# A change to a kernel

A Trainium2 kernel in Tile. Each change is traced through the code before it is run; then its result is given, and at the end why.

## The inputs

From the reference program:

~~~python
kernel_name = 'mk_adj_preln_d2_adj_512_d2737d'
def setup_inputs(seed: int = 0):
    np.random.seed(seed)
    _w = jnp.asarray
    def _rec_inputs():
        import jax
        import jax.numpy as jnp
        _gk = jax.random.key(seed)
        x = 7.22e-05 + 1 * jax.random.normal(jax.random.fold_in(_gk, 1), (64, 256, 512), jnp.float32)
        _a = jax.random.bernoulli(jax.random.fold_in(_gk, 2), 0.03125, (256, 256))
        _af = _a.astype(jnp.float32)
        adj = _af
        return x, adj
    x, adj = _rec_inputs()
    def _L0_gnn_setup():
        import jax, jax.numpy as jnp
        import numpy as np
        B, N, D = (8, 2048, 512)
        key = jax.random.key(seed)
        k1, k2, k3, k4, k5 = jax.random.split(key, 5)
        neuron_states = jax.random.normal(k1, (B, N, D), dtype=jnp.float32)
        adjacency = jax.random.randint(k2, (N, N), 0, 2).astype(jnp.float32)
        scale = 1.0 / np.sqrt(D)
        Wq = jax.random.normal(k3, (D, D), dtype=jnp.float32) * scale
        Wk = jax.random.normal(k4, (D, D), dtype=jnp.float32) * scale
        Wv = jax.random.normal(k5, (D, D), dtype=jnp.float32) * scale
        return {'neuron_states': neuron_states, 'adjacency': adjacency, 'Wq': Wq, 'Wk': Wk, 'Wv': Wv}
    _L0_gnn_all = _L0_gnn_setup()
    _L0_gnn_in = {k: v for k, v in _L0_gnn_all.items() if k in ('Wq', 'Wk', 'Wv', )}
    del _L0_gnn_all
    def _L1_gnn_setup():
        import jax, jax.numpy as jnp
        import numpy as np
        B, N, D, O = (8, 4096, 512, 512)
        key = jax.random.key(seed)
        k1, k2, k3, k4 = jax.random.split(key, 4)
        x = jax.random.normal(k1, (B, N, D), dtype=jnp.float32)
        adj = jax.random.uniform(k2, (N, N), dtype=jnp.float32)
        weight = jax.random.normal(k3, (D, O), dtype=jnp.float32) * 0.02
        bias = jax.random.normal(k4, (O,), dtype=jnp.float32) * 0.02
        return {'x': x, 'adj': adj, 'weight': weight, 'bias': bias}
    _L1_gnn_all = _L1_gnn_setup()
    _L1_gnn_in = {k: v for k, v in _L1_gnn_all.items() if k in ('weight', 'bias', )}
    del _L1_gnn_all
    return {
        "x": x,
        "adj": adj,
        "L0_gnn_Wq": _L0_gnn_in["Wq"],
        "L0_gnn_Wk": _L0_gnn_in["Wk"],
        "L0_gnn_Wv": _L0_gnn_in["Wv"],
        "L1_gnn_weight": _L1_gnn_in["weight"],
        "L1_gnn_bias": _L1_gnn_in["bias"],
    }
~~~

## The kernel

This version passes the check below.

~~~python
from contextlib import ExitStack
import concourse.bass as bass
import concourse.tile as tile
from concourse import mybir
from concourse.bass import ts
from concourse.masks import make_identity
from concourse._compat import with_exitstack
F32 = mybir.dt.float32
F32R = mybir.dt.float32r
I32 = mybir.dt.int32
AF = mybir.ActivationFunctionType
ALU = mybir.AluOpType
EngineType = mybir.EngineType
EPS = 1e-5
ONE = 1.0 + 2.0**-12
NEAR = 1.0 - 2.0**-13
CROSS = 4096.0
class Plan:
    SYNC = 0.12
    def __init__(self):
        self.ops, self.writer, self.readers, self.last_pe = [], {}, {}, None
    def add(self, engine, cost, fn, reads=(), writes=(), lands=0.0):
        n = len(self.ops)
        before = set()
        for k in reads:
            if k in self.writer:
                before.add(self.writer[k])
        for k in writes:
            if k in self.writer:
                before.add(self.writer[k])
            before.update(self.readers.get(k, ()))
        for k in writes:
            self.writer[k], self.readers[k] = n, []
        for k in reads:
            if k not in writes:
                self.readers.setdefault(k, []).append(n)
        if engine == "PE":
            if self.last_pe is not None:
                before.add(self.last_pe)
            self.last_pe = n
        before.discard(n)
        self.ops.append((engine, cost, fn, before, lands))
    def order(self):
        ops = self.ops
        at, ideal = 0.0, {}
        for n, (engine, cost, *_) in enumerate(ops):
            if engine == "PE":
                ideal[n] = at
                at += cost
        due = [ideal.get(n, at + 50.0) for n in range(len(ops))]
        for n in range(len(ops) - 1, -1, -1):
            engine, cost, _, before, lands = ops[n]
            for m in before:
                e, c, *_, late = ops[m]
                due[m] = min(due[m], due[n] - c - late - (self.SYNC if e != engine else 0.0))
        left = [len(op[3]) for op in ops]
        after = [[] for _ in ops]
        for n, op in enumerate(ops):
            for m in op[3]:
                after[m].append(n)
        ready = {}
        when = [0.0] * len(ops)
        for n, k in enumerate(left):
            if not k:
                ready.setdefault(ops[n][0], []).append(n)
        free, start = {}, [0.0] * len(ops)
        for _ in ops:
            best = None
            for engine, waiting in ready.items():
                if waiting:
                    t = max(free.get(engine, 0.0), min(when[n] for n in waiting))
                    if best is None or t < best[0]:
                        best = t, engine
            t, engine = best
            n = min((n for n in ready[engine] if when[n] <= t + 0.01), key=lambda n: (due[n], n))
            ready[engine].remove(n)
            _, cost, _, _, lands = ops[n]
            start[n], free[engine] = t, t + cost
            for m in after[n]:
                same = ops[m][0] == engine and not lands
                when[m] = max(when[m], t + cost + lands + (0.0 if same else self.SYNC))
                left[m] -= 1
                if not left[m]:
                    ready.setdefault(ops[m][0], []).append(m)
        self.ends = max(free.values()), at
        return [ops[n][2] for n in sorted(range(len(ops)), key=lambda n: (start[n], n))]
    def run(self):
        for fn in self.order():
            fn()
def f(ap):
    return ap.bitcast(F32)
@with_exitstack
def kernel_body(
    ctx: ExitStack,
    tc: tile.TileContext,
    x: bass.AP,
    adj: bass.AP,
    wq: bass.AP,
    wk: bass.AP,
    wv: bass.AP,
    weight: bass.AP,
    bias: bass.AP,
    out: bass.AP,
):
    nc = tc.nc
    P = 128
    B, N, D = x.shape
    DC = D // P
    NC = N // P
    NB = 2
    TC = NB * NC
    T = NB * N
    NP = B // NB
    S = 32
    xs = x.rearrange("(i b) (c p) d -> i p (b c) d", b=NB, p=P)
    outs = out.rearrange("(i b) (c p) d -> i p (b c) d", b=NB, p=P)
    pool = ctx.enter_context(tc.tile_pool(name="pool", bufs=1))
    ps_m = ctx.enter_context(tc.tile_pool(name="ps_m", bufs=1, space=bass.MemoryType.PSUM))
    def room(name, *shape, dtype=F32, tag=None):
        return pool.tile([P, *shape], dtype, name=name, tag=tag or name)
    def parts_room(name, *shape, tag=None):
        return [room(f"{name}_{k}", *shape, dtype=F32R, tag=f"{tag or name}_{k}") for k in "uls"]
    bank = [ps_m.tile([P, 512], F32, name=f"bank{n}") for n in range(8)]
    fresh = room("fresh", TC, D)
    ring = [room(f"x_ring{n}", TC, D) for n in range(2)]
    m_p, wv_p, w_p = (parts_room(w, DC, D) for w in ("m", "wv", "w"))
    h = [room(f"h_{k}", DC, T, dtype=F32R) for k in "ul"]
    ht, h_s = [None, None], [None, None]
    def hp(k, d):
        return h[k][:, d] if k < 2 else h_s[d // 2][:, d % 2]
    wq_sb, wk_sb = room("wq_sb", DC, D, tag="gy_u"), room("wk_sb", DC, D, tag="gy_l")
    adj_low = room("adj_low", 2, D, tag="rel_u")
    v_low = room("v_low", 4, D, dtype=F32R)
    blocks = room("blocks", TC, DC, P)
    h_rel = room("h_rel", TC, D)
    bias_bc = room("bias_bc", D)
    wv_sb, w_sb = blocks.rearrange("p c d n -> p c (d n)"), ring[1]
    ident = room("ident", P)
    ones = room("ones", 1)
    low_max, low_any = room("low_max", 1), pool.tile([1, 1], I32, name="low_any")
    rooms = {}
    def changing(tag, kind, *shape, dtype=F32):
        if rooms.get(tag, (None, None))[0] != kind:
            rooms[tag] = kind, room(f"{tag}_{kind}", *shape, dtype=dtype, tag=tag)
        return rooms[tag][1]
    def late(r):
        return v_low[:, r] if r < 4 else changing("late", "parts", 8, D, dtype=F32R)[:, r - 4]
    def raw():
        return changing("rel_s", "raw", NB, D)
    def rel_third():
        return changing("rel_s", "parts", NB, NC, NC, P, dtype=F32R)
    flat_rel = h_rel.rearrange("p c d -> p (c d)")
    rel = flat_rel[:, : T * NC].rearrange("p (b k m) -> p b k m", b=NB, k=NC)
    placed = flat_rel[:, T * NC :].rearrange("p (b k t n) -> p b k t n", b=NB, k=NC, t=NC)
    stats = [
        [
            (room(f"st{j}{n}", TC, 6), room(f"mv{j}{n}", TC, 2), room(f"rs{j}{n}", TC), room(f"nb{j}{n}", TC))
            for n in range(2)
        ]
        for j in range(2)
    ]
    norms = [room(f"rn{n}", NB, NC) for n in range(2)]
    V, A, G, SP = nc.vector, nc.scalar, nc.gpsimd, nc.sync
    count = {"bank": 0}
    def next_bank():
        n = count["bank"] % 8
        count["bank"] += 1
        return bank[n], ("bank", n)
    placed_all = [("blocks", j, k) for j in range(P // S) for k in range(P // S)]
    def keys(name, n=DC):
        return [(name, k) for k in range(n)]
    def mm(out, left, right, first):
        nc.tensor.matmul(out, left, right, start=first, stop=True, skip_group_check=True)
    MM, HALF = 0.231, 0.1185
    def split_right_ps(plan, ps, key, parts, names, at, cost=0.49):
        key = key if isinstance(key, list) else [key]
        u, l, s = ((lambda p=p: p(at)) for p in parts)
        ku, kl, ks = names
        plan.add("ACT", cost, lambda: A.activation(u(), ps, AF.Copy, scale=NEAR), key, ku)
        plan.add("DVE", 0.63, lambda: V.scalar_tensor_tensor(
            s(), f(u()), ONE, ps, op0=ALU.mult, op1=ALU.subtract), [*key, *ku], ks)
        plan.add("DVE", 0.6, lambda: V.scalar_tensor_tensor(
            l(), f(s()), -CROSS, f(u()), op0=ALU.mult, op1=ALU.add), [*ku, *ks], kl)
    def split_left_ps(plan, ps, key, parts, names, at):
        u, l, s = (p(at) for p in parts)
        ku, kl, ks = names
        plan.add("ACT", 0.49, lambda: A.activation(u, ps, AF.Copy, scale=NEAR), [key], ku)
        plan.add("DVE", 0.6, lambda: V.tensor_sub(l, ps, f(u)), [key, *ku], kl)
        plan.add("DVE", 0.6, lambda: V.scalar_tensor_tensor(
            s, f(l), CROSS + 1.0, ps, op0=ALU.mult, op1=ALU.subtract), [key, *kl], ks)
    def load(plan, i, src=None, name="fresh"):
        dst = fresh if name == "fresh" else ring[i % 2]
        plan.add("SP", 0.65, lambda: SP.dma_start(out=dst, in_=xs[i]), [], keys(name, TC), lands=5.5)
    def norm(plan, i, layer, src, name):
        st, mv, rs, nb = stats[layer][i % 2]
        k = f"n{layer}{i % 2}"
        for c in range(TC):
            def chunk(c=c):
                V.bn_stats(st[:, c, :], src[:, c, :])
                V.bn_aggr(mv[:, c, :], st[:, c, :])
            plan.add("DVE", 0.84, chunk, [(name, c)], [(k, c)])
        every = keys(k, TC)
        plan.add("DVE", 0.12, lambda: V.tensor_scalar(
            rs, mv[:, :, 1], 0.0, EPS, op0=ALU.max, op1=ALU.add), every, [(k, "rs")])
        plan.add("ACT", 0.2, lambda: A.activation(rs, rs, AF.Sqrt), [], [(k, "rs")])
        def end():
            V.reciprocal(rs, rs)
            V.scalar_tensor_tensor(nb, mv[:, :, 0], -1.0, rs, op0=ALU.mult, op1=ALU.mult)
        plan.add("DVE", 0.25, end, every, [(k, "rs")])
        def relu(dst, c):
            A.activation(dst, src[:, c, :], AF.Relu, bias=nb[:, c : c + 1], scale=rs[:, c : c + 1])
        return relu, [(k, "rs")]
    def h_rows(plan, i, src=fresh, name="fresh"):
        relu, needs = norm(plan, i, 0, src, name)
        for c in range(TC):
            plan.add("ACT", 0.72, lambda c=c: relu(h_rel[:, c, :], c),
                     [(name, c), *needs], [("h_rel", c)])
    def h_place(plan):
        hv = h_rel.rearrange("p c (d e) -> p c d e", e=P)
        for j in range(P // S):
            for k in range(P // S):
                plan.add("SP", 0.65, lambda j=j, k=k: SP.dma_start(
                    out=blocks[ts(j, S), :, :, ts(k, S)], in_=hv[ts(k, S), :, :, ts(j, S)]),
                    keys("h_rel", TC), [("blocks", j, k)], lands=2.3)
    def h_turn(plan):
        def turn(k):
            ht[k] = room(f"ht{k}", 2, T, tag=f"h_s{k}")
            for d in range(2):
                V.transpose(ht[k][:, d].rearrange("p (c n) -> p c n", c=TC), blocks[:, :, 2 * k + d])
        for k in range(2):
            plan.add("DVE", 1.16, lambda k=k: turn(k), placed_all, [("h_s", 2 * k), ("h_s", 2 * k + 1)])
    def h_parts(plan):
        u, l = h
        def third(k, at):
            h_s[k] = room(f"hs{k}", 2, T, dtype=F32R, tag=f"h_s{k}")
            V.scalar_tensor_tensor(h_s[k], f(l[:, at]), CROSS, f(u[:, at]), op0=ALU.mult, op1=ALU.subtract)
        for k in range(2):
            d = 2 * k
            at = slice(d, d + 2)
            ku, kl, ks = ([(f"h_{q}", d), (f"h_{q}", d + 1)] for q in "uls")
            plan.add("ACT", 0.96, lambda k=k, at=at: A.activation(
                u[:, at], ht[k], AF.Copy, scale=NEAR), ks, ku)
            plan.add("DVE", 1.14, lambda k=k, at=at: V.tensor_sub(
                l[:, at], ht[k], f(u[:, at])), [*ks, *ku], kl)
            plan.add("DVE", 1.14, lambda k=k, at=at: third(k, at), [*ku, *kl], ks)
    waiting = []
    def finish(plan):
        while waiting:
            waiting.pop(0)()
    def unit(plan, first, second, drain):
        ps, key = next_bank()
        for cost, fn, reads in first(ps):
            plan.add("PE", cost, fn, reads, [key])
        finish(plan)
        if second is None:
            drain(ps, key)
            return
        plan.add("ACT", 0.49, lambda: A.activation(ps, ps, AF.Copy, scale=ONE), [], [key])
        def rest():
            for cost, fn, reads in second(ps):
                plan.add("PE", cost, fn, reads, [key])
            drain(ps, key)
        waiting.append(rest)
    def three(left, right, names_l, names_r, cost, outs=None):
        def group(k, ds, begin):
            def first(ps):
                for d in ds:
                    for n, (o, lf, rt) in enumerate(outs(ps, k, d) if outs else [(ps, left(k, d), right(k, d))]):
                        mm(o, lf, rt, begin and d == ds[0] and n == 0)
            return first
        def first(ps):
            for k, ds, begin in ((0, (0, 1), True), (0, (2, 3), False), (1, (0, 1, 2, 3), False)):
                yield cost * len(ds), (lambda go=group(k, ds, begin): go(ps)), [
                    n for d in ds for n in (*names_l(k, d), *names_r(k, d))]
        def second(ps):
            ds = (0, 1, 2, 3)
            yield cost * len(ds), (lambda go=group(2, ds, False): go(ps)), [
                n for d in ds for n in (*names_l(2, d), *names_r(2, d))]
        return first, second
    def named(*names):
        return lambda k, d: [(names[k], d)]
    def gy_half(b):
        return lambda k, d: [("gy_" + "uls"[k], d, b)]
    def gy_both(d):
        return [[("gy_" + k, d, b) for b in range(NB)] for k in "uls"]
    h_named = named("h_u", "h_l", "h_s")
    def g_stage(plan, i):
        for e in range(DC):
            first, second = three(
                lambda k, d, e=e: m_p[k][:, d, ts(e, P)], hp,
                named("m_u", "m_l", "m_s"), h_named, MM)
            unit(plan, first, second, lambda ps, key, e=e: split_right_ps(
                plan, ps, key, [lambda at, q=q: q[:, at, :] for q in gy],
                gy_both(e), e))
    held = []
    def v_stage(plan, i, exact, blocks_of=range(4), hold=False):
        for c in blocks_of:
            first, second = three(
                lambda k, d, c=c: hp(k, d)[:, ts(c, P)], lambda k, d: wv_p[k][:, d, :],
                h_named, named("wv_u", "wv_l", "wv_s"), MM)
            rows = [[("late", 3 * c + k)] for k in range(3)]
            if c == 1 and not exact:
                rows[2] = keys("late", 12)[4:]
            def drain(ps, key, c=c, rows=rows):
                split_right_ps(plan, ps, key, [lambda at, k=k: late(3 * c + k) for k in range(3)], rows, None)
            unit(plan, first, second, (lambda ps, key, go=drain: held.append(lambda: go(ps, key))) if hold else drain)
    def scores(plan, i):
        rn = norms[i % 2]
        for b in range(NB):
            def outs_of(ps, k, d, b=b):
                return [
                    (ps[:, ts(n, N)], gy[k][:, d, ts(b * NC + n, P)], hp(k, d)[:, ts(b, N)])
                    for n in range(NC)
                ]
            first, second = three(None, None, gy_half(b), h_named, 2 * HALF, outs_of)
            def drain(ps, key, b=b):
                plan.add("DVE", 0.6, lambda: V.tensor_mul(
                    rel[:, b].rearrange("p k m -> p (k m)"), ps, f(adjt[0]).rearrange("p k m -> p (k m)")),
                    [key, "adjt"], [("h_rel", b)])
                for k in range(NC):
                    plan.add("ACT", 0.53, lambda k=k: A.activation(
                        ps[:, ts(k, N)], rel[:, b, k], AF.Square, accum_out=rn[:, b, k : k + 1]),
                        [("h_rel", b)], [key, (f"rn{i % 2}", b, k)])
            unit(plan, first, second, drain)
    def turn_scores(plan, i):
        rn, name = norms[i % 2], f"rn{i % 2}"
        sums = [(name, b, k) for b in range(NB) for k in range(NC)]
        plan.add("ACT", 0.2, lambda: A.activation(rn, rn, AF.Sqrt), [], sums)
        plan.add("DVE", 0.12, lambda: V.reciprocal(rn, rn), [], sums)
        rv = rel.rearrange("p b k (t m) -> p (b k t) m", m=P)
        pv = placed.rearrange("p b k t n -> p (b k t) n")
        for j in range(P // S):
            for k in range(P // S):
                plan.add("SP", 0.65, lambda j=j, k=k: SP.dma_start(
                    out=pv[ts(j, S), :, ts(k, S)], in_=rv[ts(k, S), :, ts(j, S)]),
                    [("h_rel", 0), ("h_rel", 1)], [("placed", j, k)], lands=2.1)
        halves = [("raw", b) for b in range(NB)]
        for b in range(NB):
            for k in range(NC):
                plan.add("DVE", 0.33, lambda b=b, k=k: V.transpose(
                    raw()[:, b].rearrange("p (t k n) -> p t k n", t=NC, k=NC)[:, :, k], placed[:, b, k]),
                    [("placed", j, t) for j in range(P // S) for t in range(P // S)] + [("h_rel", 2), ("h_rel", 3)], halves if not b and not k else halves[b : b + 1])
        def whole(ap):
            return ap.rearrange("p b t k n -> p (b t k n)")
        def flat_raw():
            return raw().rearrange("p b d -> p (b d)")
        u, l = (whole(part) for part in rel_p)
        plan.add("ACT", 0.96, lambda: A.activation(u, flat_raw(), AF.Copy, scale=NEAR), halves, ["rel_u"])
        plan.add("DVE", 1.14, lambda: V.tensor_sub(l, flat_raw(), f(u)), [*halves, "rel_u"], ["rel_l"])
        plan.add("DVE", 1.14, lambda: V.scalar_tensor_tensor(
            whole(rel_third()), f(l), CROSS, f(u), op0=ALU.mult, op1=ALU.subtract), ["rel_u", "rel_l"], halves)
    def attend(plan, i, exact):
        slot, rn = i % 2, norms[i % 2]
        for c in range(TC):
            b, n = divmod(c, NC)
            def group(ps, k, b=b, n=n):
                def go():
                    left = rel_p[k] if k < 2 else rel_third()
                    for m in range(NC):
                        mm(ps, left[:, b, m, n], late(3 * (b * NC + m) + k), k == 0 and m == 0)
                names = [["rel_u"], ["rel_l"], [("raw", 0), ("raw", 1)]][k]
                return 2 * MM, go, [*names, *(("late", 3 * (b * NC + m) + k) for m in range(NC))]
            def first(ps, group=group):
                yield group(ps, 0)
                yield group(ps, 1)
            def second(ps, group=group):
                yield group(ps, 2)
            def drain(ps, key, b=b, n=n, c=c):
                plan.add("DVE", 0.63, lambda: V.scalar_tensor_tensor(
                    ring[slot][:, c, :], ps, rn[:, b, n : n + 1], ring[slot][:, c, :],
                    op0=ALU.mult, op1=ALU.add), [key, (f"rn{i % 2}", b, n)], [(f"x{slot}", c)])
                if c + 1 == TC:
                    layer_1(plan, i, exact)
            unit(plan, first, second, drain)
    def layer_1(plan, i, exact):
        slot = i % 2
        relu, needs = norm(plan, i, 1, ring[slot], f"x{slot}")
        for c in range(TC):
            x_c = [(f"x{slot}", c), *needs]
            if not exact:
                plan.add("ACT", 0.72, lambda c=c: relu(changing("late", "h2", 8, D)[:, c], c), x_c,
                         keys("late", 12)[4:] if not c else [("late", 4 + c)])
                continue
            u, l = 3 + 2 * c, 4 + 2 * c
            k = [("raw", c % 2)]
            plan.add("ACT", 0.72, lambda c=c: relu(raw()[:, c % 2], c), x_c,
                     [("raw", 0), ("raw", 1)] if not c else k)
            plan.add("ACT", 0.53, lambda c=c, u=u: A.copy(late(u), raw()[:, c % 2]), k, [("late", u)])
            plan.add("DVE", 0.6, lambda c=c, u=u, l=l: V.tensor_sub(
                late(l), raw()[:, c % 2], f(late(u))), [*k, ("late", u)], [("late", l)])
        for c in range(TC):
            plan.add("POOL", 1.4, lambda c=c: G.tensor_tensor(
                ring[slot][:, c, :], ring[slot][:, c, :], bias_bc, ALU.add), [], [(f"x{slot}", c)])
    def gather(plan, i, exact):
        right = adjt[0]
        for b in range(NB):
            for d0 in range(0, DC, 2):
                def first(ps, b=b, d0=d0):
                    def go():
                        for d in range(2):
                            for m in range(NC):
                                c = b * NC + m
                                lefts = [late(3 + 2 * c + k) for k in range(2)] if exact else [
                                    changing("late", "h2", 8, D)[:, c]]
                                for n, left in enumerate(lefts):
                                    mm(ps[:, ts(d, N)], left[:, ts(d0 + d, P)], right[:, m, :],
                                       d == 0 and m == 0 and n == 0)
                    needs = ["adjt", *(
                        ("late", r) for m in range(NC) for c in [b * NC + m]
                        for r in ((3 + 2 * c, 4 + 2 * c) if exact else (4 + c,)))]
                    yield 8 * HALF if exact else 8 * 0.216, go, needs
                def drain(ps, key, b=b, d0=d0):
                    split_left_ps(
                        plan, ps.rearrange("p (d n) -> p d n", d=2), key,
                        [lambda at, q=q: q[:, d0 : d0 + 2, ts(b, N)] for q in gy],
                        [[(f"gy_{k}", d0, b), (f"gy_{k}", d0 + 1, b)] for k in "uls"], None)
                unit(plan, first, None, drain)
    def mix(plan, i, blocks_of=range(4)):
        slot = i % 2
        for c in blocks_of:
            b = c // NC
            first, second = three(
                lambda k, d, c=c: gy[k][:, d, ts(c, P)], lambda k, d: w_p[k][:, d, :],
                gy_half(b), named("w_u", "w_l", "w_s"), MM)
            def drain(ps, key, c=c):
                plan.add("DVE", 0.6, lambda: V.tensor_add(
                    ring[slot][:, c, :], ps, ring[slot][:, c, :]), [key], [(f"x{slot}", c)])
            unit(plan, first, second, drain)
    def store(plan, i):
        slot = i % 2
        plan.add("POOL", 0.8, lambda: G.dma_start(out=outs[i], in_=ring[slot]),
                 keys(f"x{slot}", TC), [], lands=6.0)
    adj_sb = adj_low[:, 0].rearrange("p (c n) -> p c n", c=NC)
    low = adj_low[:, 1].bitcast(I32)
    A.dma_start(out=adj_sb, in_=adj.rearrange("(c p) n -> p c n", p=P))
    for e in range(DC):
        SP.dma_start(out=wq_sb[:, e], in_=wq[e * P : (e + 1) * P, :])
        A.dma_start(out=wk_sb[:, e], in_=wk[e * P : (e + 1) * P, :])
    SP.dma_start(out=ring[0][:, :2], in_=xs[0][:, :2])
    A.dma_start(out=ring[0][:, 2:], in_=xs[0][:, 2:])
    A.dma_start(out=wv_sb, in_=wv.rearrange("(c p) d -> p c d", p=P))
    SP.dma_start(out=fresh, in_=xs[1])
    A.dma_start(
        out=bias_bc, in_=bass.AP(tensor=bias.tensor, offset=bias.offset, ap=[[0, P], [1, D]])
    )
    SP.dma_start(out=w_sb, in_=weight.rearrange("(c p) d -> p c d", p=P))
    G.memset(ones, 1.0)
    warm = h_rel[:, 0, :P]
    G.memset(warm, 0.0)
    make_identity(nc, ident)
    in_order = {EngineType.PE, EngineType.DVE, EngineType.Activation, EngineType.SP, EngineType.Pool}
    def before_pairs():
        A.activation(low_max, ones, AF.Sqrt)
        for _ in range(8):
            mm(bank[7][:, :P], warm, warm, True)
        V.tensor_single_scalar(low, adj_low[:, 0].bitcast(I32), 0xFFF, op=ALU.bitwise_and)
        V.tensor_reduce(low_max, low, axis=mybir.AxisListType.X, op=ALU.max)
        mm(bank[7][0:1, 0:1], low_max, ones, True)
        V.tensor_copy(low_any, bank[7][0:1, 0:1])
        for m in range(NC):
            for n in range(NC):
                nc.tensor.transpose(bank[6][:, ts(m * NC + n, P)], adj_sb[:, n, ts(m, P)], ident)
        for e in range(DC):
            for i in range(DC):
                mm(bank[i], wq_sb[:, e, ts(i, P)], wk_sb[:, e, :], e == 0)
        plan = Plan()
        h_rows(plan, 0, ring[0], "x0")
        plan.run()
        plan = Plan()
        for i in range(DC):
            split_right_ps(plan, bank[i], ("bank", i), [lambda at, q=q: q[:, at, :] for q in m_p],
                           [[("m_u", i)], [("m_l", i)], [("m_s", i)]], i)
        plan.run()
    with tc.manual_schedule(engines=in_order):
        before_pairs()
    gy = parts_room("gy", DC, T)
    rel_p = [room(f"rel_{k}", NB, NC, NC, P, dtype=F32R) for k in "ul"]
    adjt = []
    inexact = nc.values_load(low_any[0:1, 0:1], min_val=0, max_val=P * 0xFFF)
    def first_turn(plan):
        for d in range(DC):
            ps, key = next_bank()
            def go(ps=ps, d=d):
                for c in range(TC):
                    nc.tensor.transpose(ps[:, ts(c, P)], h_rel[:, c, ts(d, P)], ident)
            def copy(ps=ps, k=d // 2, d=d % 2):
                if not d:
                    ht[k] = room(f"ht{k}", 2, T, tag=f"h_s{k}")
                A.copy(ht[k][:, d], ps)
            plan.add("PE", 0.44, go, keys("h_rel", TC), [key])
            plan.add("ACT", 0.49, copy, [key, *([("h_s", d - 1)] if d % 2 else [])], [("h_s", d)])
    def turn_wv(plan):
        for d in range(DC):
            ps, key = next_bank()
            def go(ps=ps, d=d):
                for e in range(DC):
                    nc.tensor.transpose(ps[:, ts(e, P)], wv_sb[:, e, ts(d, P)], ident)
            plan.add("PE", 0.44, go, placed_all, [key])
            split_right_ps(plan, ps, key, [lambda at, q=q: q[:, at, :] for q in wv_p],
                           [[("wv_u", d)], [("wv_l", d)], [("wv_s", d)]], d)
    def split_w(plan):
        for d in range(DC):
            split_right_ps(plan, w_sb[:, d], [("x1", d)], [lambda at, q=q: q[:, at, :] for q in w_p],
                           [[("w_u", d)], [("w_l", d)], [("w_s", d)]], d)
    def pairs(exact):
        count["bank"] = 4
        waiting.clear()
        rooms.clear()
        plan = Plan()
        adjt[:] = [room("adjt_r", NC, N, dtype=F32R, tag="adjt") if exact else room("adjt", NC, N)]
        plan.add("ACT", 0.49, lambda: A.copy(adjt[0].rearrange("p m n -> p (m n)"), bank[6]), [("bank", 6)], ["adjt"])
        first_turn(plan)
        h_parts(plan)
        turn_wv(plan)
        g_stage(plan, 0)
        h_rows(plan, 1)
        h_place(plan)
        load(plan, 2)
        v_stage(plan, 0, exact, (0,))
        scores(plan, 0)
        v_stage(plan, 0, exact, (1, 2, 3))
        split_w(plan)
        finish(plan)
        turn_scores(plan, 0)
        h_turn(plan)
        h_parts(plan)
        attend(plan, 0, exact)
        for i in range(1, NP):
            load(plan, i, name=f"x{i % 2}")
            if i + 1 < NP:
                h_rows(plan, i + 1)
                h_place(plan)
            if i + 2 < NP:
                load(plan, i + 2)
            g_stage(plan, i)
            v_stage(plan, i, exact, (0,))
            v_stage(plan, i, exact, (1,), hold=True)
            scores(plan, i)
            gather(plan, i - 1, exact)
            while held:
                held.pop(0)()
            v_stage(plan, i, exact, (2, 3))
            turn_scores(plan, i)
            if i + 1 < NP:
                waiting.append(lambda: (h_turn(plan), h_parts(plan)))
                mix(plan, i - 1)
                attend(plan, i, exact)
            else:
                mix(plan, i - 1, (0, 1))
                attend(plan, i, exact)
                mix(plan, i - 1, (2, 3))
                finish(plan)
            store(plan, i - 1)
        gather(plan, NP - 1, exact)
        mix(plan, NP - 1)
        finish(plan)
        store(plan, NP - 1)
        with tc.manual_schedule(engines=in_order):
            plan.run()
    with tc.If(inexact < 1) as either:
        pairs(True)
    with either.Else():
        pairs(False)
_INS = ["x", "adj", "L0_gnn_Wq", "L0_gnn_Wk", "L0_gnn_Wv", "L1_gnn_weight", "L1_gnn_bias"]
_OUTS = [((64, 256, 512), "float32")]
def kernel(**inputs):
    import numpy as _np
    import concourse.bacc as _bacc
    import concourse.tile as _tile
    from concourse import mybir as _mybir
    from concourse.bass_utils import run_bass_kernel_spmd as _run
    nc = _bacc.Bacc("TRN2", target_bir_lowering=False, num_devices=1)
    arrays, args = {}, []
    for name in _INS:
        a = _np.ascontiguousarray(inputs[name])
        arrays[f"in_{name}_dram"] = a
        args.append(nc.dram_tensor(f"in_{name}_dram", a.shape, _mybir.dt.from_np(a.dtype), kind="ExternalInput").ap())
    for i, (shape, dtype) in enumerate(_OUTS):
        dt = _mybir.dt.from_np(_np.dtype(dtype))
        args.append(nc.dram_tensor(f"out_{i}_dram", shape, dt, kind="ExternalOutput").ap())
    with _tile.TileContext(nc) as tc:
        kernel_body(tc, *args)
    r = _run(nc, [arrays], core_ids=[0])
    got = tuple(r.results[0][f"out_{i}_dram"] for i in range(len(_OUTS)))
    return got[0]
~~~

## The check

Each version is built for the chip and then run in the instruction-level simulator with its race detector on. The run must end, and the outputs must be finite and agree with the reference within bounds. A version can fail by a data race, a semaphore race, a deadlock, NaN or inf, wrong values, a read of memory that it has not written, or a refusal by the build. The simulator fills memory that was never written with NaN and refuses most reads of bytes that still belong to an earlier tile. Tile gives a tile its slot at its first write; tiles of one tag take their slots in the order in which the code first writes them, while other ready work may be reordered; a deadlock over slots is found when the kernel is built.

## Change 1, to the kernel above

~~~diff
--- before.py
+++ after.py
@@ -137,6 +137,7 @@
     wv_sb, w_sb = blocks.rearrange("p c d n -> p c (d n)"), ring[1]
     ident = room("ident", P)
     ones = room("ones", 1)
+    wq_last, wk_last = room("wq_last", D), room("wk_last", D)
     low_max, low_any = room("low_max", 1), pool.tile([1, 1], I32, name="low_any")
     rooms = {}
     def changing(tag, kind, *shape, dtype=F32):
@@ -229,11 +230,12 @@
                 V.transpose(ht[k][:, d].rearrange("p (c n) -> p c n", c=TC), blocks[:, :, 2 * k + d])
         for k in range(2):
             plan.add("DVE", 1.16, lambda k=k: turn(k), placed_all, [("h_s", 2 * k), ("h_s", 2 * k + 1)])
+    def h_third(k):
+        u, l = (part[:, 2 * k : 2 * k + 2] for part in h)
+        h_s[k] = room(f"hs{k}", 2, T, dtype=F32R, tag=f"h_s{k}")
+        V.scalar_tensor_tensor(h_s[k], f(l), CROSS, f(u), op0=ALU.mult, op1=ALU.subtract)
     def h_parts(plan):
         u, l = h
-        def third(k, at):
-            h_s[k] = room(f"hs{k}", 2, T, dtype=F32R, tag=f"h_s{k}")
-            V.scalar_tensor_tensor(h_s[k], f(l[:, at]), CROSS, f(u[:, at]), op0=ALU.mult, op1=ALU.subtract)
         for k in range(2):
             d = 2 * k
             at = slice(d, d + 2)
@@ -242,7 +244,7 @@
                 u[:, at], ht[k], AF.Copy, scale=NEAR), ks, ku)
             plan.add("DVE", 1.14, lambda k=k, at=at: V.tensor_sub(
                 l[:, at], ht[k], f(u[:, at])), [*ks, *ku], kl)
-            plan.add("DVE", 1.14, lambda k=k, at=at: third(k, at), [*ku, *kl], ks)
+            plan.add("DVE", 1.14, lambda k=k: h_third(k), [*ku, *kl], ks)
     waiting = []
     def finish(plan):
         while waiting:
@@ -322,11 +324,30 @@
                         ps[:, ts(k, N)], rel[:, b, k], AF.Square, accum_out=rn[:, b, k : k + 1]),
                         [("h_rel", b)], [key, (f"rn{i % 2}", b, k)])
             unit(plan, first, second, drain)
-    def turn_scores(plan, i):
+    def turn_scores(plan, i, by_pe=False):
         rn, name = norms[i % 2], f"rn{i % 2}"
         sums = [(name, b, k) for b in range(NB) for k in range(NC)]
         plan.add("ACT", 0.2, lambda: A.activation(rn, rn, AF.Sqrt), [], sums)
         plan.add("DVE", 0.12, lambda: V.reciprocal(rn, rn), [], sums)
+        if by_pe:
+            u, l = (part.rearrange("p b t k n -> p b (t k n)") for part in rel_p)
+            for b in range(NB):
+                ps, key = next_bank()
+                def go(ps=ps, b=b):
+                    for t in range(NC):
+                        for k in range(NC):
+                            nc.tensor.transpose(ps[:, ts(t * NC + k, P)], rel[:, b, k, ts(t, P)], ident)
+                def third(b=b):
+                    V.scalar_tensor_tensor(rel_third()[:, b].rearrange("p t k n -> p (t k n)"),
+                                           f(l[:, b]), CROSS, f(u[:, b]), op0=ALU.mult, op1=ALU.subtract)
+                plan.add("PE", 0.44, go, [("h_rel", b)], [key])
+                plan.add("ACT", 0.49, lambda ps=ps, b=b: A.activation(
+                    u[:, b], ps, AF.Copy, scale=NEAR), [key], [("rel_u", b)])
+                plan.add("DVE", 0.63, lambda ps=ps, b=b: V.tensor_sub(
+                    l[:, b], ps, f(u[:, b])), [key, ("rel_u", b)], [("rel_l", b)])
+                plan.add("DVE", 0.6, third, [("rel_u", b), ("rel_l", b)],
+                         [("raw", 0), ("raw", 1)] if not b else [("raw", 1)])
+            return
         rv = rel.rearrange("p b k (t m) -> p (b k t) m", m=P)
         pv = placed.rearrange("p b k t n -> p (b k t) n")
         for j in range(P // S):
@@ -334,7 +355,7 @@
                 plan.add("SP", 0.65, lambda j=j, k=k: SP.dma_start(
                     out=pv[ts(j, S), :, ts(k, S)], in_=rv[ts(k, S), :, ts(j, S)]),
                     [("h_rel", 0), ("h_rel", 1)], [("placed", j, k)], lands=2.1)
-        halves = [("raw", b) for b in range(NB)]
+        halves, rel_u, rel_l = ([(name, b) for b in range(NB)] for name in ("raw", "rel_u", "rel_l"))
         for b in range(NB):
             for k in range(NC):
                 plan.add("DVE", 0.33, lambda b=b, k=k: V.transpose(
@@ -345,10 +366,10 @@
         def flat_raw():
             return raw().rearrange("p b d -> p (b d)")
         u, l = (whole(part) for part in rel_p)
-        plan.add("ACT", 0.96, lambda: A.activation(u, flat_raw(), AF.Copy, scale=NEAR), halves, ["rel_u"])
-        plan.add("DVE", 1.14, lambda: V.tensor_sub(l, flat_raw(), f(u)), [*halves, "rel_u"], ["rel_l"])
+        plan.add("ACT", 0.96, lambda: A.activation(u, flat_raw(), AF.Copy, scale=NEAR), halves, rel_u)
+        plan.add("DVE", 1.14, lambda: V.tensor_sub(l, flat_raw(), f(u)), [*halves, *rel_u], rel_l)
         plan.add("DVE", 1.14, lambda: V.scalar_tensor_tensor(
-            whole(rel_third()), f(l), CROSS, f(u), op0=ALU.mult, op1=ALU.subtract), ["rel_u", "rel_l"], halves)
+            whole(rel_third()), f(l), CROSS, f(u), op0=ALU.mult, op1=ALU.subtract), [*rel_u, *rel_l], halves)
     def attend(plan, i, exact):
         slot, rn = i % 2, norms[i % 2]
         for c in range(TC):
@@ -358,8 +379,7 @@
                     left = rel_p[k] if k < 2 else rel_third()
                     for m in range(NC):
                         mm(ps, left[:, b, m, n], late(3 * (b * NC + m) + k), k == 0 and m == 0)
-                names = [["rel_u"], ["rel_l"], [("raw", 0), ("raw", 1)]][k]
-                return 2 * MM, go, [*names, *(("late", 3 * (b * NC + m) + k) for m in range(NC))]
+                return 2 * MM, go, [(("rel_u", "rel_l", "raw")[k], b), *(("late", 3 * (b * NC + m) + k) for m in range(NC))]
             def first(ps, group=group):
                 yield group(ps, 0)
                 yield group(ps, 1)
@@ -425,6 +445,9 @@
             def drain(ps, key, c=c):
                 plan.add("DVE", 0.6, lambda: V.tensor_add(
                     ring[slot][:, c, :], ps, ring[slot][:, c, :]), [key], [(f"x{slot}", c)])
+                if i + 1 == NP:
+                    plan.add("SP", 0.65, lambda: SP.dma_start(
+                        out=outs[i][:, c, :], in_=ring[slot][:, c, :]), [(f"x{slot}", c)], [], lands=3.0)
             unit(plan, first, second, drain)
     def store(plan, i):
         slot = i % 2
@@ -434,10 +457,12 @@
     low = adj_low[:, 1].bitcast(I32)
     A.dma_start(out=adj_sb, in_=adj.rearrange("(c p) n -> p c n", p=P))
     for e in range(DC):
-        SP.dma_start(out=wq_sb[:, e], in_=wq[e * P : (e + 1) * P, :])
-        A.dma_start(out=wk_sb[:, e], in_=wk[e * P : (e + 1) * P, :])
-    SP.dma_start(out=ring[0][:, :2], in_=xs[0][:, :2])
-    A.dma_start(out=ring[0][:, 2:], in_=xs[0][:, 2:])
+        (to_q, to_k) = (wq_sb[:, e], wk_sb[:, e]) if e + 1 < DC else (wq_last, wk_last)
+        SP.dma_start(out=to_q, in_=wq[e * P : (e + 1) * P, :])
+        A.dma_start(out=to_k, in_=wk[e * P : (e + 1) * P, :])
+        if e == 1:
+            SP.dma_start(out=ring[0][:, :2], in_=xs[0][:, :2])
+            A.dma_start(out=ring[0][:, 2:], in_=xs[0][:, 2:])
     A.dma_start(out=wv_sb, in_=wv.rearrange("(c p) d -> p c d", p=P))
     SP.dma_start(out=fresh, in_=xs[1])
     A.dma_start(
@@ -449,27 +474,26 @@
     G.memset(warm, 0.0)
     make_identity(nc, ident)
     in_order = {EngineType.PE, EngineType.DVE, EngineType.Activation, EngineType.SP, EngineType.Pool}
+    def m_products(e, rows=range(DC)):
+        for i in rows:
+            left, right = (wq_sb[:, e], wk_sb[:, e]) if e + 1 < DC else (wq_last, wk_last)
+            mm(bank[i], left[:, ts(i, P)], right, e == 0)
     def before_pairs():
-        A.activation(low_max, ones, AF.Sqrt)
+        A.activation(norms[1][:, 0, 0:1], ones, AF.Sqrt)
         for _ in range(8):
             mm(bank[7][:, :P], warm, warm, True)
         V.tensor_single_scalar(low, adj_low[:, 0].bitcast(I32), 0xFFF, op=ALU.bitwise_and)
         V.tensor_reduce(low_max, low, axis=mybir.AxisListType.X, op=ALU.max)
+        m_products(0)
         mm(bank[7][0:1, 0:1], low_max, ones, True)
         V.tensor_copy(low_any, bank[7][0:1, 0:1])
         for m in range(NC):
             for n in range(NC):
                 nc.tensor.transpose(bank[6][:, ts(m * NC + n, P)], adj_sb[:, n, ts(m, P)], ident)
-        for e in range(DC):
-            for i in range(DC):
-                mm(bank[i], wq_sb[:, e, ts(i, P)], wk_sb[:, e, :], e == 0)
+        for e in range(1, DC - 1):
+            m_products(e)
         plan = Plan()
         h_rows(plan, 0, ring[0], "x0")
-        plan.run()
-        plan = Plan()
-        for i in range(DC):
-            split_right_ps(plan, bank[i], ("bank", i), [lambda at, q=q: q[:, at, :] for q in m_p],
-                           [[("m_u", i)], [("m_l", i)], [("m_s", i)]], i)
         plan.run()
     with tc.manual_schedule(engines=in_order):
         before_pairs()
@@ -478,17 +502,38 @@
     adjt = []
     inexact = nc.values_load(low_any[0:1, 0:1], min_val=0, max_val=P * 0xFFF)
     def first_turn(plan):
+        u, l = h
         for d in range(DC):
             ps, key = next_bank()
             def go(ps=ps, d=d):
                 for c in range(TC):
                     nc.tensor.transpose(ps[:, ts(c, P)], h_rel[:, c, ts(d, P)], ident)
-            def copy(ps=ps, k=d // 2, d=d % 2):
-                if not d:
-                    ht[k] = room(f"ht{k}", 2, T, tag=f"h_s{k}")
-                A.copy(ht[k][:, d], ps)
             plan.add("PE", 0.44, go, keys("h_rel", TC), [key])
-            plan.add("ACT", 0.49, copy, [key, *([("h_s", d - 1)] if d % 2 else [])], [("h_s", d)])
+            plan.add("ACT", 0.49, lambda ps=ps, d=d: A.activation(
+                u[:, d], ps, AF.Copy, scale=NEAR), [key], [("h_u", d)])
+            plan.add("DVE", 0.63, lambda ps=ps, d=d: V.tensor_sub(
+                l[:, d], ps, f(u[:, d])), [key, ("h_u", d)], [("h_l", d)])
+        for k in range(2):
+            kept = [(f"h_{q}", d) for q in "ul" for d in (2 * k, 2 * k + 1)]
+            plan.add("DVE", 1.14, lambda k=k: h_third(k), kept, [("h_s", 2 * k), ("h_s", 2 * k + 1)])
+    def last_m(plan):
+        for i in range(DC):
+            plan.add("PE", 0.86, lambda i=i: m_products(DC - 1, (i,)), [], [("bank", i)])
+            split_right_ps(plan, bank[i], ("bank", i), [lambda at, q=q: q[:, at, :] for q in m_p],
+                           [[("m_u", i)], [("m_l", i)], [("m_s", i)]], i)
+    def first_g(plan):
+        banks = [next_bank() for _ in range(DC)]
+        for k in range(3):
+            for e, (ps, key) in enumerate(banks):
+                def go(e=e, k=k, ps=ps):
+                    for d in range(DC):
+                        mm(ps, m_p[k][:, d, ts(e, P)], hp(k, d), k == 0 and d == 0)
+                if k == 2:
+                    plan.add("ACT", 0.49, lambda ps=ps: A.activation(ps, ps, AF.Copy, scale=ONE), [], [key])
+                plan.add("PE", 4 * MM, go, [
+                    *((("m_u", "m_l", "m_s")[k], d) for d in range(DC)), *((("h_u", "h_l", "h_s")[k], d) for d in range(DC))], [key])
+        for e, (ps, key) in enumerate(banks):
+            split_right_ps(plan, ps, key, [lambda at, q=q: q[:, at, :] for q in gy], gy_both(e), e)
     def turn_wv(plan):
         for d in range(DC):
             ps, key = next_bank()
@@ -510,24 +555,26 @@
         adjt[:] = [room("adjt_r", NC, N, dtype=F32R, tag="adjt") if exact else room("adjt", NC, N)]
         plan.add("ACT", 0.49, lambda: A.copy(adjt[0].rearrange("p m n -> p (m n)"), bank[6]), [("bank", 6)], ["adjt"])
         first_turn(plan)
-        h_parts(plan)
+        last_m(plan)
+        count["bank"] = 4
         turn_wv(plan)
-        g_stage(plan, 0)
         h_rows(plan, 1)
         h_place(plan)
         load(plan, 2)
-        v_stage(plan, 0, exact, (0,))
+        first_g(plan)
+        v_stage(plan, 0, exact, (0, 1))
         scores(plan, 0)
-        v_stage(plan, 0, exact, (1, 2, 3))
-        split_w(plan)
+        v_stage(plan, 0, exact, (2, 3))
+        turn_scores(plan, 0, by_pe=True)
         finish(plan)
-        turn_scores(plan, 0)
         h_turn(plan)
         h_parts(plan)
+        split_w(plan)
         attend(plan, 0, exact)
         for i in range(1, NP):
+            last = i + 1 == NP
             load(plan, i, name=f"x{i % 2}")
-            if i + 1 < NP:
+            if not last:
                 h_rows(plan, i + 1)
                 h_place(plan)
             if i + 2 < NP:
@@ -539,22 +586,20 @@
             gather(plan, i - 1, exact)
             while held:
                 held.pop(0)()
+            if last:
+                turn_scores(plan, i, by_pe=True)
             v_stage(plan, i, exact, (2, 3))
-            turn_scores(plan, i)
-            if i + 1 < NP:
+            if not last:
+                turn_scores(plan, i)
                 waiting.append(lambda: (h_turn(plan), h_parts(plan)))
                 mix(plan, i - 1)
-                attend(plan, i, exact)
-            else:
-                mix(plan, i - 1, (0, 1))
-                attend(plan, i, exact)
-                mix(plan, i - 1, (2, 3))
-                finish(plan)
+            attend(plan, i, exact)
+            if last:
+                mix(plan, i - 1)
+                gather(plan, i, exact)
             store(plan, i - 1)
-        gather(plan, NP - 1, exact)
         mix(plan, NP - 1)
         finish(plan)
-        store(plan, NP - 1)
         with tc.manual_schedule(engines=in_order):
             plan.run()
     with tc.If(inexact < 1) as either:
~~~

### Trace

1. The hunks, in order.
- Two tiles `wq_last`, `wk_last`, [128,512] fp32.
- `third` hoisted to `h_third`; same tags `h_s0`, `h_s1`.
- `turn_scores(by_pe)`: PE transposes of `rel` into two banks, split into `rel_p` and `rel_third()` (tag `rel_s`).
- Keys `rel_u`, `rel_l`, `raw` become per b, also in `attend`.
- `mix` stores the last pair per c from SP.
- Weight chunk 3 loads into the new tiles; `ring[0]` loads move earlier.
- `m_products`: chunks 0 to 2 into banks 0-3 before the If; warm-up Sqrt writes `norms[1]`.
- `first_turn` splits from PSUM; `last_m` adds chunk 3 inside the branch; `first_g` is new.
- `pairs`: bank counter reset to 4, prologue and last trip reordered, final `store` removed.

2. SBUF per partition, in bytes. fresh 8192, ring 16384, m/wv/w parts 73728, h 16384, h_s 8192, gy 24576 (holding `wq_sb`, `wk_sb`), rel_u 4096, rel_l 4096, rel_s 4096, v_low 8192, late 16384, blocks 8192, h_rel 8192, bias_bc 2048, adjt 2048, ident 512: 205312. Small tiles, padded to at least 32 bytes each: stats 4 × (96+32+32+32) = 768, norms 64, three singles 96: 206240. The new tiles add 4096: 210336. The Trainium skill, "SBUF — State Buffer", gives about 208 KiB usable, 212992 bytes. Roughly 2.6 KB stays free; even padding each of the 21 small tiles to 128 bytes (2688 against 928) gives 212096, which fits.

3. Does the M accumulation survive the split? `mm(bank[i], ..., e == 0)` starts banks 0-3 at e = 0, and e = 1, 2 add. Between them only banks 7 and 6 are written. The Trainium skill, "PSUM — Partial Sum Buffer", states that a starting matmul clears the written-bits of its own bank only and that only TensorE changes them. In the branch, `count["bank"] = 4` sends `first_turn` to banks 4, 5, 6, 7. `last_m` then adds e = 3 with start false, and each split reads `("bank", i)` after it. Bank 6 is read into `adjt` under key `("bank", 6)` before the d = 2 transposes overwrite it. The four chunks sum as before. Chunk 3 sits in tiles of its own tags, so `gy` taking tags `gy_u`, `gy_l` inside the branch waits only on reads traced before the If. The warm-up write to `norms[1]` is overwritten by `accum_out` in `scores(1)`, as after any earlier trip.

4. Prologue banks. `turn_wv` takes 4-7 after the reset; its writes follow the `first_turn` readers by key. It reads `blocks` under `placed_all`, and `h_place` is added later, so it waits. `h_rows(1)` writes `h_rel` after the `first_turn` transposes. `first_g` takes counts 8-11, banks 0-3, with start at `k == 0 and d == 0`, after the `last_m` splits. The ONE scaling falls between k = 1 and k = 2 under the bank key, matching `unit`. `h_s` is read at run time and `h_third` runs first through keys `("h_s", d)`. The first part values equal the old ones, since the fp32 copy to `ht` was exact.

5. Is `rel` complete when `turn_scores(0, by_pe=True)` is planned? `v_stage` (0,1) takes banks 4, 5; `scores` 6, 7; `v_stage` (2,3) 0, 1. The unit for c = 2 runs `finish`, which drains scores b = 1. So both `("h_rel", b)` writers and all four `rn` keys exist. The transposes take banks 2, 3, while the pending rest of c = 3 holds bank 1. `scores` writes `h_rel` 0, 1 after the `h_place` reads by key.

6. Layout of the PE turn. The old path wrote `raw[p, b, t, k, n]` as the transpose of `rel[:, b, k, t*128:]`. The new one puts the same block at column `(t * NC + k) * P`, and `u[:, b]` is `(t k n)`. Both agree; 4 × 128 columns fill one bank, and these transposes do not accumulate. `tensor_sub` has one PSUM input. b = 0 `third` writes both raw keys and creates the tile; b = 1 follows through `("raw", 1)`.

7. Tag `rel_s` in the prologue. `attend(0)` reads `rel_third()` with kind still "parts". In exact mode `layer_1` c = 0 writes both raw keys, so it follows every attend reader. `split_w` now follows `h_parts`; it reads `("x1", d)`, and `load(1, name="x1")` is added later and waits. First use of `w_p` is `mix(0)`.

8. Last trip, i = 31, banks. Each middle trip uses 22 banks; take the start as s. `g_stage` s to s+3, v0 s+4, v1 held s+5, scores s+6, s+7, gather s+8 to s+11, the held drain, `by_pe` s+12, s+13. Modulo 8, s+13 is the held bank, but its drain is already planned, and the key orders the transposes after it. Scores b = 1 was drained by the first gather unit.

9. Last trip, kind of `rel_s`. Exact mode applies, since adj is 0 or 1 and `0xFFF` masks to zero. `layer_1(30)` is planned in the first `g_stage(31)` unit. Its raw readers precede `third` b = 0 by key, and the kind flips raw to parts. `attend(31)` reads it. Closed by `[("raw", 0), ("raw", 1)] if not b`.

10. Last trip, `late` rows. `gather(30)` reads rows 3-10 before the held drain (3-5) and c = 2, 3 (6-11) are planned. The first `attend` unit has b = 0 and reads rows 0-5; its `finish` drains c = 3 before b = 1 units. The first `mix(30)` unit finishes attend c = 3 and plans `layer_1(31)`, before `gather(31)`. In non-exact mode kinds run h2, parts (c = 1 writes keys 4-11 last in its chain), h2.

11. Does `gather(31)` overwrite `gy` under a pending `mix(30)`? Its first unit runs `finish`, planning mix c = 3's `gy_s` read, before its own drain. `store(30)` follows all four drains into `ring[0]`. And `mix(30)` still reads gather-30 data in `gy`, since nothing between writes it. In `mix(31)`, all gather drains are planned first, having no second half.

12. Stores. `i + 1 == NP` holds only for `mix(31)`: four DMAs `outs[31][:, c, :]`, each after its add and the POOL bias write on `(x1, c)`. `finish` plans c = 3. Pairs 0-30 go through `store`. All rows are covered; SP to DRAM has no cast.

13. Weighing. No certain fault was found. The riskiest access is chunk 3 accumulating inside the branch onto banks 0-3 begun outside; `count["bank"] = 4` keeps every other write off them until the splits. Residual risks are the tight SBUF total and slot order of tags across the If. The version should pass.

Verdict before the run: it passes the check (chance of passing: 72 in 100).

### Result

The version passed the check.

## Why change 1 passed

A near version deadlocked:

~~~text
DeadlockException: Deadlock detected!
Tile gy_u_181 (needed by I-328, InstActivation from kernel.py::179) is waiting for a slot of tag 'gy_u' (without tag= or offset=, a tile's tag is its name) of pool 'pool' (bufs=1); all of that tag's slots are held by wq_sb_83.
If the tiles on a line above must be live at the same time, raise bufs= for their tag or give some of them another tag.
  line 623, in kernel: with _tile.TileContext(nc) as tc:
~~~

From that version to this one:

~~~diff
--- before.py
+++ after.py
@@ -138,4 +138,5 @@
     ident = room("ident", P)
     ones = room("ones", 1)
+    wq_last, wk_last = room("wq_last", D), room("wk_last", D)
     low_max, low_any = room("low_max", 1), pool.tile([1, 1], I32, name="low_any")
     rooms = {}
@@ -457,6 +458,7 @@
     A.dma_start(out=adj_sb, in_=adj.rearrange("(c p) n -> p c n", p=P))
     for e in range(DC):
-        SP.dma_start(out=wq_sb[:, e], in_=wq[e * P : (e + 1) * P, :])
-        A.dma_start(out=wk_sb[:, e], in_=wk[e * P : (e + 1) * P, :])
+        (to_q, to_k) = (wq_sb[:, e], wk_sb[:, e]) if e + 1 < DC else (wq_last, wk_last)
+        SP.dma_start(out=to_q, in_=wq[e * P : (e + 1) * P, :])
+        A.dma_start(out=to_k, in_=wk[e * P : (e + 1) * P, :])
         if e == 1:
             SP.dma_start(out=ring[0][:, :2], in_=xs[0][:, :2])
@@ -475,5 +477,6 @@
     def m_products(e, rows=range(DC)):
         for i in rows:
-            mm(bank[i], wq_sb[:, e, ts(i, P)], wk_sb[:, e, :], e == 0)
+            left, right = (wq_sb[:, e], wk_sb[:, e]) if e + 1 < DC else (wq_last, wk_last)
+            mm(bank[i], left[:, ts(i, P)], right, e == 0)
     def before_pairs():
         A.activation(norms[1][:, 0, 0:1], ones, AF.Sqrt)
~~~

The prologue could most easily break where `last_m` moves the chunk-3 product into the branch. `wq_sb` and `wk_sb` carry tags `gy_u` and `gy_l` in a pool with `bufs=1`, so the `u` and `l` parts of `gy` get their slots only once the weight tiles are released.

In the near version `m_products` read `wq_sb[:, e, ts(i, P)]` and `wk_sb[:, e, :]` for every e, so `last_m` read them inside `pairs`, which is traced under both `tc.If` and `either.Else()`. The message says `gy_u_181`, needed by the activation I-328, waits for the slot held by `wq_sb_83`. That activation is likely the `u` write of the `split_right_ps` that ends `first_g`.

The rule comes from the message and the pool code: two tiles of one tag cannot be live together with one slot. The message does not say why the release never comes; likely a tile written outside and read in both branches is freed only after the whole If, while `gy_u` is needed within it.

This version closes it with `(wq_sb[:, e], wk_sb[:, e]) if e + 1 < DC else (wq_last, wk_last)`: chunks 0 to 2 are read in `before_pairs`, chunk 3 from tiles with their own tags. The original kernel was safe because all four chunks were read before the If. A chip run: not run.

The trace in hindsight. Step 3 decided it: "Chunk 3 sits in tiles of its own tags", so `gy` waits only on reads traced before the If.

Step 2's counts hold: 16 stats, 2 norms and 3 singles are 21 small tiles, and the sums 205312, 210336 and 212096 recount correctly. Step 1 is loose on `raw`: its keys were already per b, and only the read in `attend` narrowed. Step 10 has one false detail: in non-exact mode c = 1 does not write keys 4-11 "last in its chain". `split_right_ps` plans the `u` write, then the `s` write, then the `l` write; `rows[2]`, which holds keys 4-11, goes with the `s` write, and the `l` write to row 4 follows it. The order still holds, since the `s` write waits for every earlier access to those keys. Step 13 named the tag slots only as a residual risk, while the near version deadlocked there.

The result settles the SBUF fit and the slot order across the If, both of which the build decides. Step 2's padding sizes were a guess.

To carry over. When a read moves from before a `tc.If` into its branches, check whether the tile read shares a `bufs=1` tag with a tile first written inside the branch; here that pairing deadlocked at build, and tiles with their own tags did not.
